# Pacing the Pool engine's gathers and scatters with small memsets, and issuing the edge-feature load earlier on the SP queue

A Trainium2 kernel in raw Bass, reviewed for correctness before it was run.

## The reference

~~~python
import numpy as np
import jax
import jax.numpy as jnp
def _softmax(x, axis=-1):
    return jax.nn.softmax(x, axis=axis)
def _gelu(x):
    return jax.nn.gelu(x, approximate=True)
def _silu(x):
    return jax.nn.silu(x)
def _sigmoid(x):
    return jax.nn.sigmoid(x)
def _layernorm(x, axis=-1, eps=1e-05):
    m = jnp.mean(x, axis=axis, keepdims=True)
    v = jnp.var(x, axis=axis, keepdims=True)
    return (x - m) / jnp.sqrt(v + eps)
def _scatter_add(tgt, idx, src, axis=0):
    return tgt.at[idx].add(src)
def _segment_sum(src, seg, n):
    return jax.ops.segment_sum(src, seg, n)
kernel_name = 'mk_gnn_resnorm_d2_gnn_r64_2f5480'
def setup_inputs(seed: int=0):
    np.random.seed(seed)
    _w = jnp.asarray
    def _rec_inputs():
        import jax
        import jax.numpy as jnp
        _gk = jax.random.key(seed)
        x = -0.0008691 + 1 * jax.random.normal(jax.random.fold_in(_gk, 1), (50000, 128), jnp.float32)
        src = jax.random.randint(jax.random.fold_in(_gk, 2), (12500,), 0, 50000, jnp.int32)
        dst = jax.random.randint(jax.random.fold_in(_gk, 3), (12500,), 0, 50000, jnp.int32)
        _o = jnp.argsort(dst, stable=True)
        src = src[_o]
        dst = dst[_o]
        edge_attr_128 = -8.513e-05 + 0.999844 * jax.random.normal(jax.random.fold_in(_gk, 12), (12500, 128), jnp.float32)
        edge_type_8 = jax.random.randint(jax.random.fold_in(_gk, 14), (12500,), 0, 8, jnp.int32)
        return (x, src, dst, edge_attr_128, edge_type_8)
    x, src, dst, edge_attr_128, edge_type_8 = _rec_inputs()
    def _L0_gnn_setup():
        import jax, jax.numpy as jnp
        import numpy as np
        N_NODES = 10000
        N_EDGES = 10000
        D = 128
        key = jax.random.key(seed)
        ks = jax.random.split(key, 10)
        sc = 1.0 / np.sqrt(D)
        return {'node_features': jax.random.normal(ks[0], (N_NODES, D), jnp.float32), 'edge_features': jax.random.normal(ks[1], (N_EDGES, D), jnp.float32), 'src': jax.random.randint(ks[2], (N_EDGES,), 0, N_NODES), 'dst': jax.random.randint(ks[3], (N_EDGES,), 0, N_NODES), 'W_node': jax.random.normal(ks[4], (D, D), jnp.float32) * sc, 'b_node': jnp.zeros((D,), jnp.float32), 'W_edge': jax.random.normal(ks[5], (D, D), jnp.float32) * sc, 'b_edge': jnp.zeros((D,), jnp.float32), 'W_msg': jax.random.normal(ks[6], (D, D), jnp.float32) * sc, 'b_msg': jnp.zeros((D,), jnp.float32)}
    _L0_gnn_all = _L0_gnn_setup()
    _L0_gnn_in = {k: v for k, v in _L0_gnn_all.items() if k in ('W_node', 'b_node', 'W_edge', 'b_edge', 'W_msg', 'b_msg')}
    del _L0_gnn_all
    def _L1_gnn_setup():
        import jax, jax.numpy as jnp
        import numpy as np
        N_NODES = 50000
        N_EDGES = 500000
        F_DIM = 128
        N_REL = 8
        N_LAYERS = 2
        NEG_SLOPE = 0.2
        def _segment_softmax(logits, seg, num_segments):
            m = jax.ops.segment_max(logits, seg, num_segments=num_segments)
            m = jax.lax.stop_gradient(m)
            e = jnp.exp(logits - m[seg])
            denom = jax.ops.segment_sum(e, seg, num_segments=num_segments)
            return e / (denom[seg] + 1e-16)
        def _rgat_layer(h, src, dst, edge_type, W, q, k, b):
            n = h.shape[0]
            xw = jnp.einsum('nf,rfg->rng', h, W)
            out_j = xw[edge_type, src]
            out_i = xw[edge_type, dst]
            logits = jax.nn.leaky_relu((out_i @ q + out_j @ k)[:, 0], NEG_SLOPE)
            alpha = _segment_softmax(logits, dst, n)
            agg = jax.ops.segment_sum(alpha[:, None] * out_j, dst, num_segments=n)
            return agg + b
        key = jax.random.key(seed)
        ks = jax.random.split(key, 6)
        x = jax.random.normal(ks[0], (N_NODES, F_DIM), dtype=jnp.float32)
        edge_index = jax.random.randint(ks[1], (2, N_EDGES), 0, N_NODES)
        edge_type = jax.random.randint(ks[2], (N_EDGES,), 0, N_REL)
        W = jax.random.normal(ks[3], (N_LAYERS, N_REL, F_DIM, F_DIM), dtype=jnp.float32) * (1.0 / np.sqrt(F_DIM)).astype(np.float32)
        att_q = jax.random.normal(ks[4], (N_LAYERS, F_DIM, 1), dtype=jnp.float32) * 0.1
        att_k = jax.random.normal(ks[5], (N_LAYERS, F_DIM, 1), dtype=jnp.float32) * 0.1
        bias = jnp.zeros((N_LAYERS, F_DIM), dtype=jnp.float32)
        return {'x': x, 'W': W, 'att_q': att_q, 'att_k': att_k, 'bias': bias, 'edge_index': edge_index, 'edge_type': edge_type}
    _L1_gnn_all = _L1_gnn_setup()
    _L1_gnn_in = {k: v for k, v in _L1_gnn_all.items() if k in ('W', 'att_q', 'att_k', 'bias')}
    del _L1_gnn_all
    return {'x': x, 'src': src, 'dst': dst, 'edge_attr_128': edge_attr_128, 'edge_type_8': edge_type_8, 'L0_gnn_W_node': _L0_gnn_in['W_node'], 'L0_gnn_b_node': _L0_gnn_in['b_node'], 'L0_gnn_W_edge': _L0_gnn_in['W_edge'], 'L0_gnn_b_edge': _L0_gnn_in['b_edge'], 'L0_gnn_W_msg': _L0_gnn_in['W_msg'], 'L0_gnn_b_msg': _L0_gnn_in['b_msg'], 'L1_gnn_W': _L1_gnn_in['W'], 'L1_gnn_att_q': _L1_gnn_in['att_q'], 'L1_gnn_att_k': _L1_gnn_in['att_k'], 'L1_gnn_bias': _L1_gnn_in['bias']}
def reference(x, src, dst, edge_attr_128, edge_type_8, L0_gnn_W_node, L0_gnn_b_node, L0_gnn_W_edge, L0_gnn_b_edge, L0_gnn_W_msg, L0_gnn_b_msg, L1_gnn_W, L1_gnn_att_q, L1_gnn_att_k, L1_gnn_bias):
    import jax
    import jax.numpy as jnp
    def _L0_gnn_ref(node_features, edge_features, src, dst, W_node, b_node, W_edge, b_edge, W_msg, b_msg):
        import jax, jax.numpy as jnp
        import numpy as np
        N_NODES = 10000
        N_EDGES = 10000
        D = 128
        h = node_features @ W_node.T + b_node
        e = edge_features @ W_edge.T + b_edge
        msg = h[src] + e
        msg = msg @ W_msg.T + b_msg
        n = node_features.shape[0]
        s = jax.ops.segment_sum(msg, dst, num_segments=n)
        deg = jax.ops.segment_sum(jnp.ones(dst.shape, msg.dtype), dst, num_segments=n)
        return s / jnp.maximum(deg, 1.0)[:, None]
    def _L1_gnn_ref(x, W, att_q, att_k, bias, edge_index, edge_type):
        import jax, jax.numpy as jnp
        import numpy as np
        N_NODES = 50000
        N_EDGES = 500000
        F_DIM = 128
        N_REL = 8
        N_LAYERS = 2
        NEG_SLOPE = 0.2
        def _segment_softmax(logits, seg, num_segments):
            m = jax.ops.segment_max(logits, seg, num_segments=num_segments)
            m = jax.lax.stop_gradient(m)
            e = jnp.exp(logits - m[seg])
            denom = jax.ops.segment_sum(e, seg, num_segments=num_segments)
            return e / (denom[seg] + 1e-16)
        def _rgat_layer(h, src, dst, edge_type, W, q, k, b):
            n = h.shape[0]
            xw = jnp.einsum('nf,rfg->rng', h, W)
            out_j = xw[edge_type, src]
            out_i = xw[edge_type, dst]
            logits = jax.nn.leaky_relu((out_i @ q + out_j @ k)[:, 0], NEG_SLOPE)
            alpha = _segment_softmax(logits, dst, n)
            agg = jax.ops.segment_sum(alpha[:, None] * out_j, dst, num_segments=n)
            return agg + b
        src, dst = (edge_index[0], edge_index[1])
        h = x
        for l in range(W.shape[0]):
            h = _rgat_layer(h, src, dst, edge_type, W[l], att_q[l], att_k[l], bias[l])
            h = jax.nn.relu(h)
        return h
    edge_index = jnp.stack([src, dst])
    x = _layernorm(x + _L0_gnn_ref(x, edge_attr_128, src, dst, L0_gnn_W_node, L0_gnn_b_node, L0_gnn_W_edge, L0_gnn_b_edge, L0_gnn_W_msg, L0_gnn_b_msg), axis=-1)
    x = _layernorm(x + _L1_gnn_ref(x, L1_gnn_W, L1_gnn_att_q, L1_gnn_att_k, L1_gnn_bias, edge_index, edge_type_8), axis=-1)
    return x
_drawn_inputs = setup_inputs
def setup_inputs(seed=0):
    import zlib
    import numpy as np
    out = dict(_drawn_inputs(seed))
    spreads = {'L0_gnn_b_node': (0.0, 0.293),
     'L0_gnn_b_edge': (0.0, 0.289),
     'L0_gnn_b_msg': (0.0, 0.268),
     'L1_gnn_bias': (0.0, 0.1)}
    factors = {'L1_gnn_att_q': 51.166, 'L1_gnn_att_k': 45.233}
    for name, (base, spread) in spreads.items():
        noise = np.random.default_rng([zlib.crc32(name.encode()), seed]).standard_normal(out[name].shape)
        drawn = base * np.exp(spread * noise) if base else spread * noise
        out[name] = jnp.asarray(drawn.astype(out[name].dtype))
    for name, factor in factors.items():
        out[name] = (out[name] * factor).astype(out[name].dtype)
    return out
~~~

## The kernel before

This version passed the check below.

Parts that the change does not touch are left out, as marked.

~~~python
from contextlib import ExitStack
import concourse.bass as bass
from concourse import mybir
ALU = mybir.AluOpType
ACT = mybir.ActivationFunctionType
AX = mybir.AxisListType
F32 = mybir.dt.float32
BF16 = mybir.dt.bfloat16
I32 = mybir.dt.int32
U8 = mybir.dt.uint8
P = 128
EPS = 1e-5
SLOPE = 0.2
BIG = 1.0e30
SKIP = 1.0e6
G = 7
class Tally:
    def __init__(self, eng, sem):
        self.eng, self.sem, self.n = eng, sem, 0
    def of(self, ins):
        ins.then_inc(self.sem, 1)
        self.n += 1
        return ins
    def wait(self, n=None):
        self.eng.wait_ge(self.sem, self.n if n is None else n)
    def step(self, ins):
        self.of(ins)
        self.wait()
def graph_layers(nc, x, src, dst, ea, typ, w_node, b_node, w_edge, b_edge, w_msg, b_msg, w_rel, att_q,
                 att_k, bias, out):
    N, D = x.shape
    E = src.shape[0]
    R = w_rel.shape[1]
    TL = -(-E // P)
    TL += -TL % G
    NG = TL // G
    EP = P * TL
    FULL = E // TL
    REST = E - FULL * TL
    assert D == P and FULL == P - 1 and 0 < REST < TL and TL <= P
    BR = 6
    BC = N // P // BR
    BREM = N - BC * BR * P
    assert BREM <= P and (N // P) % BR == 0
    SLOTS = 4
    K_A = 2
    REST_STEPS = BC + 1 - K_A - 4 * NG
    HEAD = [3, REST_STEPS - 3]
    K_H = [K_A + 2 * NG, K_A + 2 * NG + HEAD[0] + NG]
    K_M = [K_H[j] + HEAD[j] for j in range(2)]
    assert REST_STEPS >= 0 and NG % 2 == 0 and HEAD[0] >= 2
    HOLD, HELD = NG // 2 - 1, NG // 2 + 2
    GD = G * D
    x1_table = nc.dram_tensor("x1_table", (EP, D), F32).ap()
    h1_table = nc.dram_tensor("h1_table", (EP, D), F32).ap()
    src_cols = nc.dram_tensor("src_cols", (TL, P), F32).ap()
    typ_cols = nc.dram_tensor("typ_cols", (TL, P), U8).ap()
    with ExitStack() as ctx:
        def sb(name, shape, dt=F32):
            return ctx.enter_context(nc.sbuf_tensor(name, shape, dt))
        def sem(name):
            return ctx.enter_context(nc.semaphore(name))
        xs = sb("xs", [P, TL, D])
        ysz = sb("ysz", [P, TL + 1, D])
        xd = sb("xd", [P, TL, D])
        work = sb("work", [P, 2, GD])
        stage = sb("stage", [P, SLOTS * BR * D])
        mats = sb("mats", [P, TL * R])
        hot = sb("hot", [P, TL, R], U8)
        tmpk = sb("tmpk", [P, G, R])
        opT = sb("opT", [P, 2, GD])
        typB = sb("typB", [P, TL, P], U8)
        wr = sb("wr", [P, R, D])
        identS = sb("identS", [P, P + 2])
        ones = sb("ones", [P, P])
        carryF = sb("carryF", [P, P])
        carryB = sb("carryB", [P, P])
        bias_row = sb("bias_row", [P, 2, P])
        relu_row = sb("relu_row", [P, 2, P])
        turn = sb("turn", [P, P + 1])
        far = sb("far", [P, P])
        carry = turn[:, 0:P]
        wqk = sb("wqk", [P, 2, R, 2])
        qk = sb("qk", [P, 2, 2])
        bcol = sb("bcol", [P, 4])
        first = sb("first", [P, 1])
        epsc = sb("epsc", [P, 1])
        srcI = sb("srcI", [P, TL], I32)
        dstI = sb("dstI", [P, TL], I32)
        dstG = sb("dstG", [P, TL], I32)
        outI = sb("outI", [P, TL], I32)
        posI = sb("posI", [P, TL], I32)
        cols = {n: sb("c_" + n, [P, TL]) for n in
                ("same", "next", "pre", "suf", "rcp", "typ", "src1", "lg", "fm", "m", "t0")}
        colbf = sb("colbf", [P, 2, TL + 1], BF16)
        st = sb("st", [P, 2, 2 * BR, 6])
        sm = sb("sm", [P, 2, 2 * BR, 2])
        df = sb("df", [P, 2, 2 * BR])
        sd = sb("sd", [P, 2, 2 * BR])
        rs = sb("rs", [P, 2, 2 * BR])
        nm = sb("nm", [P, 2, 2 * BR])
        st7 = sb("st7", [P, G, 6])
        sm7 = sb("sm7", [P, G, 2])
        df7 = sb("df7", [P, G])
        sd7 = sb("sd7", [P, G])
        rs7 = sb("rs7", [P, 2, G])
        nm7 = sb("nm7", [P, 2, G])
        ps_y = ctx.enter_context(nc.psum_tensor("ps_y", [P, 2, 1024], F32))
        ps_t = ctx.enter_context(nc.psum_tensor("ps_t", [P, 1024], F32))
        ps_k = ctx.enter_context(nc.psum_tensor("ps_k", [P, 512], F32))
        ps_s = ctx.enter_context(nc.psum_tensor("ps_s", [P, 512], F32))
        ident = identS[:, 1:P + 1]
        ys = ysz[:, 1:TL + 1, :]
        same, nxt, pre, suf, rcp = (cols[n] for n in ("same", "next", "pre", "suf", "rcp"))
        typF, src1, lg, fm, mx, t0 = (cols[n] for n in ("typ", "src1", "lg", "fm", "m", "t0"))
        scr = xd[:, 0:16, :].rearrange("p a b -> p (a b)")
        prevI, nextI, typI, aboveI, diffI, lowI, dstF, srcF = (
            scr[:, j * P:j * P + TL].bitcast(I32) if j < 6 else scr[:, j * P:j * P + TL] for j in range(8))
        diags = scr[:, 8 * P:10 * P]
        spread = xd[:, 52:55, :].rearrange("p a b -> p (a b)")
        w_sm = scr[:, 10 * P:13 * P].rearrange("p (a b) -> p a b", a=3)
        w_mT = scr[:, 13 * P:14 * P]
        b_rep = scr[:, 14 * P:15 * P]
        bm_row = scr[:, 15 * P:16 * P]
        colsT = xd[:, 16:18, :].rearrange("p a b -> p (a b)")
        typT8 = xd[:, 18, 0:P // 4].bitcast(U8)
        wT = xd[:, 20:36, :]
        w_all = xd[:, 36:52, :]
        m_node, m_edge, c_row, sel0 = (mats[:, n * P:(n + 1) * P] for n in range(4))
        q8 = mats[:].rearrange("p (t r) -> p t r", r=R)
        srcB = work[:, 0, :]
        stepT = work[:, 1, 0:GD // 2].bitcast(BF16)
        hits = work[:, 1, GD // 2:GD // 2 + G * TL // 2].bitcast(BF16).rearrange("p (t c) -> p t c", c=TL)
        def slot(c):
            b = c % SLOTS
            return stage[:, b * BR * D:(b + 1) * BR * D].rearrange("p (r d) -> p r d", d=D)
        def grp(t, g):
            return t[:, bass.ds(g * G, G), :] if not isinstance(g, int) else t[:, g * G:g * G + G, :]
        def grpc(t, g):
            return t[:, bass.ds(g * G, G)] if not isinstance(g, int) else t[:, g * G:g * G + G]
        def row_of(t, c):
            return t[:, bass.ds(c, 1), :].rearrange("p a d -> p (a d)") if not isinstance(c, int) else t[:, c, :]
        def at(t, c):
            return t[:, bass.ds(c, 1)] if not isinstance(c, int) else t[:, c:c + 1]
        def wide(ap, n):
            return ap.unsqueeze(2).to_broadcast([ap.shape[0], ap.shape[1], n])
        def mid(ap, n):
            return ap.unsqueeze(1).to_broadcast([ap.shape[0], n, ap.shape[1]])
        idx_in = sem("idx_in"); par_in = sem("par_in"); w_diff = sem("w_diff"); ea_in = sem("ea_in"); w0_in = sem("w0_in"); w1_in = sem("w1_in")
        cols_out = sem("cols_out"); typB_in = sem("typB_in"); srcB_in = sem("srcB_in")
        bulk_in = [sem(f"bulk_in{b}") for b in range(SLOTS)]
        bulk_out = [sem(f"bulk_out{b}") for b in range(SLOTS)]
        xs_in = [[sem(f"xs_in{j}{u}") for u in range(2)] for j in range(3)]
        xd_in = [sem(f"xd_in{u}") for u in range(2)]
        tab_out = [[sem(f"tab_out{j}{u}") for u in range(2)] for j in range(2)]
        rows_out = sem("rows_out")
        consts = sem("consts"); fills = sem("fills"); idx_f = sem("idx_f"); idx_T = sem("idx_T"); idx_Tsb = sem("idx_Tsb")
        diag_r = sem("diag_r"); diag_p = sem("diag_p")
        wmT_p = sem("wmT_p"); wmT_s = sem("wmT_s"); wrT_p = sem("wrT_p"); wrT_s = sem("wrT_s")
        brep_r = sem("brep_r"); mix_p = sem("mix_p"); mix_s = sem("mix_s"); c_r = sem("c_r"); wqk_p = sem("wqk_p"); wqk_s = sem("wqk_s")
        prol_d = sem("prol_d")
        pro = sem("dve_steps")
        b_sum = sem("b_sum"); b_sd = sem("b_sd"); b_rs = sem("b_rs"); b_norm1 = sem("b_norm1"); b_norm2 = sem("b_norm2")
        a_T = sem("a_T"); a_Ts = sem("a_Ts"); a_msg = sem("a_msg"); a_ys = sem("a_ys")
        a_sum = sem("a_sum"); a_sd = sem("a_sd"); a_rs = sem("a_rs"); a_norm = sem("a_norm"); a_scan = sem("a_scan")
        p_step = sem("p_step"); p_row = sem("p_row"); p_ready = sem("p_ready")
        cy_in = sem("cy_in"); cy_ps = sem("cy_ps")
        f_sum = [sem(f"f_sum{j}") for j in range(3)]; f_sd = [sem(f"f_sd{j}") for j in range(3)]
        f_rs = [sem(f"f_rs{j}") for j in range(3)]; f_rows = [sem(f"f_rows{j}") for j in range(3)]
        f_T = [sem(f"f_T{j}") for j in range(2)]; f_Ts = [sem(f"f_Ts{j}") for j in range(2)]
        f_q = [sem(f"f_q{j}") for j in range(2)]; f_qs = [sem(f"f_qs{j}") for j in range(2)]
        m_T = [sem(f"m_T{j}") for j in range(2)]; m_Ts = [sem(f"m_Ts{j}") for j in range(2)]
        m_k = [sem(f"m_k{j}") for j in range(2)]; m_ks = [sem(f"m_ks{j}") for j in range(2)]
        m_mask = [sem(f"m_mask{j}") for j in range(2)]; m_used = [sem(f"m_used{j}") for j in range(2)]
        m_ys = [sem(f"m_ys{j}") for j in range(2)]
        s_arg = [sem(f"s_arg{j}") for j in range(2)]; s_exp = [sem(f"s_exp{j}") for j in range(2)]; s_alpha = [sem(f"s_alpha{j}") for j in range(2)]
        n_y = [sem(f"n_y{j}") for j in range(2)]
        refill = sem("refill")
        x_bulk = x[0:BC * BR * P].rearrange("(p r) d -> p r d", p=P)
        o_bulk = out[0:BC * BR * P].rearrange("(p r) d -> p r d", p=P)
        x1_rows = x1_table.rearrange("(p t) d -> p t d", p=P)
        h1_rows = h1_table.rearrange("(p t) d -> p t d", p=P)
        tables = [(x1_table, x1_rows), (h1_table, h1_rows)]
        def flat(v, a, n):
            return v[a:a + n]
        def load_cols(eng, dest, v, s):
            for lo, hi in WHOLE:
                eng.dma_start(dest[lo:hi, :], v[lo * TL:hi * TL].rearrange("(p t) -> p t", t=TL)).then_inc(s, 16)
            eng.dma_start(dest[FULL:P, 0:REST], v[FULL * TL:E].rearrange("(a t) -> a t", a=1)).then_inc(s, 16)
        WHOLE = ((0, 112), (112, FULL))
        N_IDX = 19
        N_PAR = 13
        block = ctx.enter_context(nc.Block())
        @block.sync
        def _(sp):
            load_cols(sp, srcI, src, idx_in)
            sp.dma_start(srcI[FULL:P, REST:TL], src[0:TL - REST].rearrange("(a t) -> a t", a=1)).then_inc(idx_in, 16)
            load_cols(sp, typI, typ, idx_in)
            sp.dma_start(typI[FULL:P, REST:TL], typ[0:TL - REST].rearrange("(a t) -> a t", a=1)).then_inc(idx_in, 16)
            sp.wait_ge(fills, 4)
            load_cols(sp, dstI, dst, idx_in)
            sp.dma_start(prevI[0:1, 1:TL], dst[0:TL - 1].rearrange("(a t) -> a t", a=1)).then_inc(idx_in, 16)
            sp.dma_start(prevI[1:FULL, :], dst[TL - 1:FULL * TL - 1].rearrange("(p t) -> p t", t=TL)).then_inc(idx_in, 16)
            sp.dma_start(prevI[FULL:P, 0:REST], dst[FULL * TL - 1:E - 1].rearrange("(a t) -> a t", a=1)).then_inc(idx_in, 16)
            for lo, hi in WHOLE:
                sp.dma_start(nextI[lo:hi, :], dst[lo * TL + 1:hi * TL + 1].rearrange("(p t) -> p t", t=TL)).then_inc(idx_in, 16)
            sp.dma_start(nextI[FULL:P, 0:REST - 1], dst[FULL * TL + 1:E].rearrange("(a t) -> a t", a=1)).then_inc(idx_in, 16)
            for lo, hi in WHOLE:
                sp.dma_start(aboveI[lo + 1:hi + 1, :], dst[lo * TL:hi * TL].rearrange("(p t) -> p t", t=TL)).then_inc(idx_in, 16)
            for c in range(SLOTS):
                sp.dma_start(slot(c), x_bulk[:, c * BR:(c + 1) * BR, :]).then_inc(bulk_in[c], 16)
            sp.dma_start(w_sm[:, 0, :], w_msg).then_inc(par_in, 16)
            sp.dma_start(w_sm[:, 1, :], w_node).then_inc(par_in, 16)
            sp.dma_start(w_sm[:, 2, :], w_edge).then_inc(par_in, 16)
            sp.dma_start(bcol[:, 0:1], b_node.unsqueeze(1)).then_inc(par_in, 16)
            sp.dma_start(bcol[:, 1:2], b_edge.unsqueeze(1)).then_inc(par_in, 16)
            sp.dma_start(bm_row, b_msg.unsqueeze(0).to_broadcast([P, D])).then_inc(par_in, 16)
            sp.dma_start(bias_row[:, 0, :], bias[0:1, :].to_broadcast([P, D])).then_inc(par_in, 16)
            sp.dma_start(bias_row[:, 1, :], bias[1:2, :].to_broadcast([P, D])).then_inc(par_in, 16)
            for j in range(2):
                sp.dma_start(qk[:, j, 0:1], att_q[j]).then_inc(par_in, 16)
                sp.dma_start(qk[:, j, 1:2], att_k[j]).then_inc(par_in, 16)
            sp.dma_start(w_all, w_rel.rearrange("l r f g -> f (l r) g")).then_inc(par_in, 16)
            sp.dma_start(wr[:], w_rel[0].rearrange("r f g -> f r g")).then_inc(w0_in, 16)
            sp.wait_ge(idx_Tsb, 2)
            sp.dma_start(src_cols, colsT[0:TL, 0:P]).then_inc(cols_out, 16)
            sp.dma_start(typ_cols, typT8[0:TL, :]).then_inc(cols_out, 16)
            sp.wait_ge(cols_out, 32)
            src_flat = src_cols.rearrange("t q -> (t q)").unsqueeze(0)
            def src_spread(g):
                part = src_flat[:, g * G * P:(g + 1) * G * P] if isinstance(g, int) else src_flat[:, bass.ds(g * (G * P), G * P)]
                sp.dma_start(srcB, part.to_broadcast([P, G * P])).then_inc(srcB_in, 16)
            src_spread(0)
            sp.dma_start(typB[:].rearrange("p t q -> p (t q)"),
                         typ_cols.rearrange("t q -> (t q)").unsqueeze(0).to_broadcast([P, EP])).then_inc(typB_in, 16)
            for lo, hi in WHOLE:
                sp.dma_start(ys[lo:hi, :, :], ea[lo * TL:hi * TL].rearrange("(p t) d -> p t d", t=TL)).then_inc(ea_in, 16)
            sp.dma_start(ys[FULL:P, 0:REST, :], ea[FULL * TL:E].unsqueeze(0)).then_inc(ea_in, 16)
            sp.dma_start(ys[FULL:P, REST:TL, :], ea[0:TL - REST].unsqueeze(0)).then_inc(ea_in, 16)
            def bulk_step(k, kb):
                b = (kb - 1) % SLOTS
                sp.wait_ge(b_norm2, k)
                sp.dma_start(o_bulk[:, bass.ds((k - 1) * BR, BR), :] if not isinstance(k, int) else
                             o_bulk[:, (k - 1) * BR:k * BR, :], slot(b)).then_inc(bulk_out[b], 16)
                if isinstance(k, int) and k + SLOTS - 1 > BC:
                    return
                sp.wait_ge(bulk_out[b], (k - 1 - b) * (16 // SLOTS) + 16)
                if isinstance(k, int) and k + SLOTS - 1 == BC:
                    sp.dma_start(slot(b)[0:BREM, 0, :], x[BC * BR * P:N]).then_inc(bulk_in[b], 16)
                    return
                c = k + SLOTS - 1
                sp.dma_start(slot(b), x_bulk[:, bass.ds(c * BR, BR), :] if not isinstance(k, int) else
                             x_bulk[:, c * BR:(c + 1) * BR, :]).then_inc(bulk_in[b], 16)
            def bulk_steps(k0, n):
                turns = (n - SLOTS - 1) // SLOTS if k0 + n > BC - SLOTS else n // SLOTS
                with sp.Fori(0, turns) as i:
                    for q in range(SLOTS):
                        bulk_step(i * SLOTS + (k0 + q), (k0 + q) % SLOTS)
                for k in range(k0 + turns * SLOTS, k0 + n):
                    bulk_step(k, k % SLOTS)
            for k in range(1, K_A):
                bulk_step(k, k % SLOTS)
            with sp.Fori(0, NG // 2 - 1) as i:
                for u in range(2):
                    sp.wait_ge(p_step, i * 2 + (u + 1))
                    src_spread(i * 2 + (u + 1))
                    for q in range(2 * u, 2 * u + 2):
                        bulk_step(i * SLOTS + (K_A + q), (K_A + q) % SLOTS)
            sp.wait_ge(p_step, NG - 1)
            src_spread(NG - 1)
            for k in range(K_A + 2 * NG - SLOTS, K_A + 2 * NG):
                bulk_step(k, k % SLOTS)
            for j in range(2):
                rows, buf = tables[j][1], (xd, ys)[j]
                if j == 1:
                    sp.wait_ge(m_used[0], NG * (R - 1) + 2)
                    sp.dma_start(wr[:], w_rel[1].rearrange("r f g -> f r g")).then_inc(w1_in, 16)
                with sp.Fori(0, NG // 2) as i:
                    for u in range(2):
                        sp.wait_ge(f_rows[j], i * 2 + (u + 1))
                        sp.dma_start(grp(rows, i * 2 + u), grp(buf, i * 2 + u)).then_inc(tab_out[j][u], 16)
                bulk_steps(K_H[j], HEAD[j] + NG)
            sp.wait_ge(b_norm2, BC + 1)
            sp.dma_start(out[BC * BR * P:N], slot(BC)[0:BREM, 0, :]).then_inc(bulk_out[BC % SLOTS], 16)
        @block.gpsimd
        def _(pool):
            nc.gpsimd.memset(prevI, -1).then_inc(fills, 1)
            nc.gpsimd.memset(nextI, -1).then_inc(fills, 1)
            nc.gpsimd.memset(aboveI, -1).then_inc(fills, 1)
            nc.gpsimd.memset(dstI[:], N).then_inc(fills, 1)
            nc.gpsimd.memset(ones[:], 1.0).then_inc(consts, 1)
            nc.gpsimd.memset(epsc[:], EPS).then_inc(consts, 1)
            nc.gpsimd.memset(identS[:], 0.0).then_inc(consts, 1)
            nc.gpsimd.memset(sel0, 0.0).then_inc(consts, 1)
            nc.gpsimd.memset(turn[:], 0.0).then_inc(consts, 1)
            pool.wait_ge(consts, 5)
            nc.gpsimd.affine_select(out=identS[:], in_=identS[:], compare_op=ALU.not_equal, fill=1.0, base=1,
                                    pattern=[[-1, P + 2]], channel_multiplier=1).then_inc(consts, 1)
            nc.gpsimd.affine_select(out=sel0, in_=sel0, compare_op=ALU.not_equal, fill=1.0, base=0,
                                    pattern=[[0, P]], channel_multiplier=1).then_inc(consts, 1)
            def gather(buf, table, idx, sems, bound, ready=None):
                for g in range(NG):
                    u = g % 2
                    if g >= 2:
                        pool.wait_ge(sems[u], 16 * G * (g // 2))
                    if ready:
                        pool.wait_ge(ready, g + 1)
                    for t in range(g * G, g * G + G):
                        extra = {} if bound is None else dict(bounds_check=bound, oob_is_err=False)
                        nc.gpsimd.indirect_dma_start(
                            out=buf[:, t, :], out_offset=None, in_=table,
                            in_offset=bass.IndirectOffsetOnAxis(ap=idx[:, t:t + 1], axis=0), **extra).then_inc(sems[u], 16)
            pool.wait_ge(idx_in, 16 * N_IDX)
            gather(xs, x, srcI, xs_in[0], None)
            pool.wait_ge(prol_d, 1)
            pool.wait_ge(cols_out, 32)
            pool.wait_ge(mix_s, 2)
            pool.wait_ge(wqk_p, 1)
            gather(xd, x, dstG, xd_in, None)
            for j in range(2):
                pool.wait_ge(p_ready, 1)
                if j == 1:
                    for g in range(NG):
                        pool.wait_ge(m_T[0], g + 1)
                        nc.gpsimd.tensor_copy(grp(xs, g), mid(relu_row[:, 0, :], G)).then_inc(refill, 1)
                for u in range(2):
                    pool.wait_ge(tab_out[j][u], 16 * NG // 2)
                gather(xs, tables[j][0], posI, xs_in[j + 1], EP - 1, ready=(a_norm, refill)[j])
            for b in range(SLOTS):
                pool.wait_ge(bulk_out[b], 16 * len(range(b, BC + 1, SLOTS)))
            for g in range(NG):
                pool.wait_ge(f_rows[2], g + 1)
                for t in range(g * G, g * G + G):
                    nc.gpsimd.indirect_dma_start(
                        out=out, out_offset=bass.IndirectOffsetOnAxis(ap=outI[:, t:t + 1], axis=0),
                        in_=xd[:, t, :], in_offset=None, bounds_check=N - 1, oob_is_err=False).then_inc(rows_out, 16)
            pool.wait_ge(rows_out, 16 * TL)
        @block.tensor
        def _(pe):
            pe.wait_ge(consts, 7)
            pe.wait_ge(idx_f, 1)
            pe.transpose(ps_s[0:TL, 0:P], srcF, ident)
            pe.transpose(ps_s[0:TL, P:2 * P], typF[:], ident).then_inc(idx_T, 1)
            pe.wait_ge(par_in, 16 * N_PAR)
            pe.transpose(ps_t[:, 0:P], w_sm[:, 0, :], ident).then_inc(wmT_p, 1)
            for a in range(2 * R):
                mm = pe.transpose(ps_y[:, a // R, a % R * P:(a % R + 1) * P], w_all[:, a, :], ident)
            mm.then_inc(wrT_p, 1)
            pe.wait_ge(diag_r, 1)
            pe.wait_ge(idx_Tsb, 2)
            pe.matmul(ps_s[:, 2 * P:4 * P], ones[:], diags, start=True, stop=True).then_inc(diag_p, 1)
            pe.wait_ge(wmT_s, 1)
            pe.matmul(ps_t[:, P:2 * P], w_sm[:, 1, :], w_mT, start=True, stop=True)
            pe.matmul(ps_t[:, 2 * P:3 * P], w_sm[:, 2, :], w_mT, start=True, stop=True)
            pe.wait_ge(brep_r, 1)
            pe.matmul(ps_t[:, 3 * P:4 * P], b_rep, w_mT, start=True, stop=True).then_inc(mix_p, 1)
            pe.wait_ge(wrT_s, 1)
            for a in range(2 * R):
                mm = pe.matmul(ps_k[:, 2 * a:2 * a + 2], wT[:, a, :], qk[:, a // R, :], start=True, stop=True)
            mm.then_inc(wqk_p, 1)
            pe.wait_ge(mix_s, 2)
            pe.wait_ge(c_r, 1)
            pe.wait_ge(ea_in, 64)
            for g in range(NG):
                pe.wait_ge(p_step, g + 1)
                for t in range(G):
                    o = ps_y[:, 1, t * P:t * P + TL + 1]
                    pe.matmul(o, stepT[:, t * P:(t + 1) * P], colbf[:, 0, :], start=True, stop=False)
                    mm = pe.matmul(o, stepT[:, t * P:(t + 1) * P], colbf[:, 1, :], start=False, stop=True)
                mm.then_inc(p_row, 1)
                u = g % 2
                pe.wait_ge(xs_in[0][u], (g // 2 + 1) * (16 * G))
                pe.wait_ge(a_Ts, g * 2 + 1)
                for t in range(G):
                    mm = pe.transpose(ps_t[:, t * P:(t + 1) * P], row_of(xs, g * G + t), ident)
                mm.then_inc(a_T, 1)
                pe.wait_ge(a_Ts, g * 2 + 2)
                for t in range(G):
                    mm = pe.transpose(ps_t[:, t * P:(t + 1) * P], row_of(ys, g * G + t), ident)
                mm.then_inc(a_T, 1)
                pe.wait_ge(a_Ts, g * 2 + 3)
                pe.wait_ge(a_ys, g + 1)
                for t in range(G):
                    o = ps_y[:, 0, t * P:(t + 1) * P]
                    pe.matmul(o, opT[:, 0, t * P:(t + 1) * P], m_node, start=True, stop=False)
                    pe.matmul(o, opT[:, 1, t * P:(t + 1) * P], m_edge, start=False, stop=False)
                    mm = pe.matmul(o, sel0, c_row, start=False, stop=True)
                mm.then_inc(a_msg, 1)
            uses = [0]
            def carry_product(mat, rhs, n):
                uses[0] += 1
                pe.wait_ge(cy_in, uses[0])
                pe.matmul(ps_s[:, 0:n], mat, rhs, start=True, stop=True).then_inc(cy_ps, 1)
            def carry_turn():
                uses[0] += 1
                pe.wait_ge(cy_in, uses[0])
                pe.transpose(ps_s[:, 0:P], turn[:, 0:P], ident).then_inc(cy_ps, 1)
            def node_scores(j):
                buf = (xd, ys)[j]
                for g in range(NG):
                    u = g % 2
                    pe.wait_ge(f_rows[j], g + 1)
                    pe.wait_ge(f_Ts[j], g + 1)
                    for t in range(G):
                        mm = pe.transpose(ps_t[:, t * P:(t + 1) * P], row_of(buf, g * G + t), ident)
                    mm.then_inc(f_T[j], 1)
                    pe.wait_ge(f_Ts[j], g + 2)
                    pe.wait_ge(f_qs[j], g + 1)
                    for t in range(G):
                        mm = pe.matmul(ps_k[:, t * R:(t + 1) * R], opT[:, u, t * P:(t + 1) * P], wqk[:, j, :, 0],
                                       start=True, stop=True)
                    mm.then_inc(f_q[j], 1)
            def relation_products(j):
                pe.wait_ge(w_diff, j + 1)
                def turn_rows(g, u, rows_in):
                    pe.wait_ge(xs_in[j + 1][u], rows_in)
                    pe.wait_ge(m_Ts[j], g + 1)
                    for t in range(G):
                        mm = pe.transpose(ps_t[:, t * P:(t + 1) * P], row_of(xs, g * G + t), ident)
                    mm.then_inc(m_T[j], 1)
                def key_scores(g, u):
                    pe.wait_ge(m_Ts[j], g + 2)
                    pe.wait_ge(m_ks[j], g + 1)
                    for t in range(G):
                        mm = pe.matmul(ps_k[:, t * R:(t + 1) * R], opT[:, u, t * P:(t + 1) * P],
                                       wqk[:, j, :, 1], start=True, stop=True)
                    mm.then_inc(m_k[j], 1)
                def products(g, u):
                    pe.wait_ge(m_ys[j], g + 1)
                    for r in range(R):
                        n = g * (R - 1) + r - 1
                        if r:
                            pe.wait_ge(m_mask[j], n + 1 + 2 * (R - 1))
                        for t in range(G):
                            rows = (work[:, n % 2, :] if r else opT[:, u, :])[:, t * P:(t + 1) * P]
                            mm = pe.matmul(ps_y[:, u, t * P:(t + 1) * P], rows, wr[:, r, :],
                                           start=(r == 0 and t % 4 == 0), stop=(r == R - 1),
                                           skip_group_check=True)
                        if r:
                            mm.then_inc(m_used[j], 1)
                pe.sem_inc(m_used[j], 2)
                turn_rows(0, 0, 16 * G)
                key_scores(0, 0)
                for g in range(NG):
                    u = g % 2
                    if g < NG - 1:
# ... lines 447 to 452 left out
            carry_product(carryF[:], t0[:, TL - 1:TL], 1)
            carry_product(carryF[:], ys[:, TL - 1, :], P)
            node_scores(0)
            for j in range(2):
# ... lines 457 to 461 left out
                carry_product(carryB[:], rcp[:, 0:1], 1)
                carry_product(carryF[:], ys[:, TL - 1, :], P)
                if j == 0:
                    node_scores(1)
        @block.scalar
        def _(act):
# ... lines 468 to 490 left out
            def bulk_sd(k, kb, first=True, second=True):
                h, lo, hi = kb % 2, 0 if first else BR, 2 * BR if second else BR
                act.wait_ge(b_sum, k + 1)
                a.activation(sd[:, h, lo:hi], df[:, h, lo:hi], ACT.Sqrt, bias=epsc[:, 0:1], scale=1.0 / D).then_inc(b_sd, 1)
            def bulk_norms(k, kb, first=True, second=True):
                h = kb % 2
                act.wait_ge(b_rs, k + 1)
                for half, c, s_ in ((0, kb, b_norm1), (1, kb - 1, b_norm2)):
                    if not (first, second)[half]:
                        continue
                    for r in range(BR):
                        n = half * BR + r
                        ins = a.activation(slot(c)[:, r, :], slot(c)[:, r, :], ACT.Identity,
                                           bias=nm[:, h, n:n + 1], scale=rs[:, h, n:n + 1])
# ... lines 505 to 514 left out
            for i in range(NG // 2):
                for u in range(2):
# ... lines 517 to 530 left out
                    bulk_sd(kB, bB)
                    out_of_psum(grp(ys, g).rearrange("p a b -> p (a b)"), ps_y[:, 0, 0:GD], a_msg, g + 1, a_ys)
                    bulk_norms(kB, bB)
            def query_rows_out(j, g, u):
# ... lines 535 to 556 left out
            for j in range(2):
# ... lines 558 to 560 left out
                def products_out(g, u):
                    out_of_psum(grp(ys, g).rearrange("p a b -> p (a b)"), ps_y[:, u, 0:GD],
                                m_used[j], (g + 1) * (R - 1) + 2, m_ys[j])
                def group(g, q, k):
# ... lines 565 to 584 left out
                for g in range(NG):
                    for t in range(G):
                        ins = a.activation(row_of(ys, g * G + t), row_of(ys, g * G + t), ACT.Copy, scale=at(lg, g * G + t))
                    ins.then_inc(n_y[j], 1)
                if j == 0:
                    for g in range(NG):
                        act.wait_ge(f_sum[1], g + 1)
                        a.activation(grp(ys, g), grp(ys, g), ACT.Relu).then_inc(f_rows[1], 1)
                        if g % 3 and g < NG - 1:
                            n = g // 3 * 2 + g % 3 - 1
# ... lines 595 to 612 left out
        def _(dve):
            v = nc.vector
            T = Tally(dve, pro)
            STT, TT, TS = v.scalar_tensor_tensor, v.tensor_tensor, v.tensor_scalar
# ... lines 617 to 675 left out
            def bulk_second(k, kb, rows=range(BR)):
                for r in rows:
                    if r == 0:
                        T.wait()
                    T.of(v.bn_stats(st[:, kb % 2, BR + r, :], slot(kb - 1)[:, r, :]))
            def bulk_sums(k, kb, lo=0, hi=2 * BR):
                h = kb % 2
                T.wait()
                sums(st[:, h, lo:hi, :], sm[:, h, lo:hi, :], df[:, h, lo:hi]).then_inc(b_sum, 1)
            def bulk_scales(k, kb, lo=0, hi=2 * BR):
                h = kb % 2
                dve.wait_ge(b_sd, k + 1)
                scales(sd[:, h, lo:hi], sm[:, h, lo:hi, :], rs[:, h, lo:hi], nm[:, h, lo:hi]).then_inc(b_rs, 1)
            def bulk_statistics(k, kb, first=True, second=True):
                if first:
# ... lines 691 to 709 left out
            def scan_rows(g, between=lambda t: None):
                for t in range(G):
                    c = g * G + t
                    T.of(STT(row_of(ys, c), row_of(ysz, c), at(same, c), row_of(ys, c), ALU.mult, ALU.add))
                    summed = T.n
                    between(t)
# ... lines 716 to 794 left out
            def whole_sums(g):
                for t in range(G):
                    c = g * G + t
                    T.of(STT(row_of(ys, c), carry, at(pre, c), row_of(ys, c), ALU.mult, ALU.add))
                T.wait()
            def row_scales(j, g):
                dve.wait_ge(f_sd[j], g + 1)
                scales(sd7[:], sm7[:], rs7[:, g % 2, :], nm7[:, g % 2, :]).then_inc(f_rs[j], 1)
            for g in range(NG):
                whole_sums(g)
                dve.wait_ge(xd_in[g % 2], (g // 2 + 1) * (16 * G))
                for t in range(G):
                    c = g * G + t
                    T.of(STT(row_of(xd, c), row_of(ys, c), at(rcp, c), row_of(xd, c), ALU.mult, ALU.add))
                if g:
                    row_scales(0, g - 1)
# ... lines 811 to 814 left out
            for j in range(2):
# ... lines 816 to 895 left out
                for g in range(NG):
                    whole_sums(g)
                    ins = TT(grp(ys, g), grp(ys, g), mid(bias_row[:, j, :], G), ALU.add)
                    if j == 0:
                        ins.then_inc(f_sum[1], 1)
# ... lines 901 to 904 left out
                    T.wait()
                    T.step(STT(grp(xd, g), grp(ys, g), 0.0, grp(xd, g), ALU.max, ALU.add))
                    stats7(xd, g)
                    sums(st7[:], sm7[:], df7[:]).then_inc(f_sum[2], 1)
                if j == 1:
                    row_scales(2, NG - 1)
_INS = ['x', 'src', 'dst', 'edge_attr_128', 'edge_type_8', 'L0_gnn_W_node', 'L0_gnn_b_node', 'L0_gnn_W_edge',
        'L0_gnn_b_edge', 'L0_gnn_W_msg', 'L0_gnn_b_msg', 'L1_gnn_W', 'L1_gnn_att_q', 'L1_gnn_att_k', 'L1_gnn_bias']
def kernel(**inputs):
# ... lines 914 to 918 left out
    for name in _INS:
        a = np.ascontiguousarray(inputs[name])
        arrays[f"in_{name}"] = a
        args.append(nc.dram_tensor(f"in_{name}", a.shape, mybir.dt.from_np(a.dtype), kind="ExternalInput").ap())
    args.append(nc.dram_tensor("out_0", inputs["x"].shape, F32, kind="ExternalOutput").ap())
# ... lines 924 to 927 left out
~~~

## The change

The edge features `ea` are loaded into `ys` before SP waits for the transposed index columns, so the largest prologue load overlaps the index work. The Pool engine now rests after each group of seven indirect DMAs by clearing a small scratch tile `pause` several times. This spaces out the gathers and the final scatter so that other DMA traffic gets through. The rests are chained on a semaphore of their own and touch no data of the computation.

~~~diff
--- before.py
+++ after.py
@@ -50,8 +50,9 @@
     K_M = [K_H[j] + HEAD[j] for j in range(2)]
     assert REST_STEPS >= 0 and NG % 2 == 0 and HEAD[0] >= 2
     HOLD, HELD = NG // 2 - 1, NG // 2 + 2
     GD = G * D
+    PAUSE = 224
     x1_table = nc.dram_tensor("x1_table", (EP, D), F32).ap()
     h1_table = nc.dram_tensor("h1_table", (EP, D), F32).ap()
     src_cols = nc.dram_tensor("src_cols", (TL, P), F32).ap()
     typ_cols = nc.dram_tensor("typ_cols", (TL, P), U8).ap()
@@ -60,8 +61,9 @@
             return ctx.enter_context(nc.sbuf_tensor(name, shape, dt))
         def sem(name):
             return ctx.enter_context(nc.semaphore(name))
         xs = sb("xs", [P, TL, D])
+        pause = sb("pause", [P, PAUSE], U8)
         ysz = sb("ysz", [P, TL + 1, D])
         xd = sb("xd", [P, TL, D])
         work = sb("work", [P, 2, GD])
         stage = sb("stage", [P, SLOTS * BR * D])
@@ -152,9 +154,9 @@
         bulk_out = [sem(f"bulk_out{b}") for b in range(SLOTS)]
         xs_in = [[sem(f"xs_in{j}{u}") for u in range(2)] for j in range(3)]
         xd_in = [sem(f"xd_in{u}") for u in range(2)]
         tab_out = [[sem(f"tab_out{j}{u}") for u in range(2)] for j in range(2)]
-        rows_out = sem("rows_out")
+        rows_out = sem("rows_out"); rested = sem("rested")
         consts = sem("consts"); fills = sem("fills"); idx_f = sem("idx_f"); idx_T = sem("idx_T"); idx_Tsb = sem("idx_Tsb")
         diag_r = sem("diag_r"); diag_p = sem("diag_p")
         wmT_p = sem("wmT_p"); wmT_s = sem("wmT_s"); wrT_p = sem("wrT_p"); wrT_s = sem("wrT_s")
         brep_r = sem("brep_r"); mix_p = sem("mix_p"); mix_s = sem("mix_s"); c_r = sem("c_r"); wqk_p = sem("wqk_p"); wqk_s = sem("wqk_s")
@@ -221,8 +223,12 @@
                 sp.dma_start(qk[:, j, 0:1], att_q[j]).then_inc(par_in, 16)
                 sp.dma_start(qk[:, j, 1:2], att_k[j]).then_inc(par_in, 16)
             sp.dma_start(w_all, w_rel.rearrange("l r f g -> f (l r) g")).then_inc(par_in, 16)
             sp.dma_start(wr[:], w_rel[0].rearrange("r f g -> f r g")).then_inc(w0_in, 16)
+            for lo, hi in WHOLE:
+                sp.dma_start(ys[lo:hi, :, :], ea[lo * TL:hi * TL].rearrange("(p t) d -> p t d", t=TL)).then_inc(ea_in, 16)
+            sp.dma_start(ys[FULL:P, 0:REST, :], ea[FULL * TL:E].unsqueeze(0)).then_inc(ea_in, 16)
+            sp.dma_start(ys[FULL:P, REST:TL, :], ea[0:TL - REST].unsqueeze(0)).then_inc(ea_in, 16)
             sp.wait_ge(idx_Tsb, 2)
             sp.dma_start(src_cols, colsT[0:TL, 0:P]).then_inc(cols_out, 16)
             sp.dma_start(typ_cols, typT8[0:TL, :]).then_inc(cols_out, 16)
             sp.wait_ge(cols_out, 32)
@@ -232,12 +238,8 @@
                 sp.dma_start(srcB, part.to_broadcast([P, G * P])).then_inc(srcB_in, 16)
             src_spread(0)
             sp.dma_start(typB[:].rearrange("p t q -> p (t q)"),
                          typ_cols.rearrange("t q -> (t q)").unsqueeze(0).to_broadcast([P, EP])).then_inc(typB_in, 16)
-            for lo, hi in WHOLE:
-                sp.dma_start(ys[lo:hi, :, :], ea[lo * TL:hi * TL].rearrange("(p t) d -> p t d", t=TL)).then_inc(ea_in, 16)
-            sp.dma_start(ys[FULL:P, 0:REST, :], ea[FULL * TL:E].unsqueeze(0)).then_inc(ea_in, 16)
-            sp.dma_start(ys[FULL:P, REST:TL, :], ea[0:TL - REST].unsqueeze(0)).then_inc(ea_in, 16)
             def bulk_step(k, kb):
                 b = (kb - 1) % SLOTS
                 sp.wait_ge(b_norm2, k)
                 sp.dma_start(o_bulk[:, bass.ds((k - 1) * BR, BR), :] if not isinstance(k, int) else
@@ -297,8 +299,15 @@
             nc.gpsimd.affine_select(out=identS[:], in_=identS[:], compare_op=ALU.not_equal, fill=1.0, base=1,
                                     pattern=[[-1, P + 2]], channel_multiplier=1).then_inc(consts, 1)
             nc.gpsimd.affine_select(out=sel0, in_=sel0, compare_op=ALU.not_equal, fill=1.0, base=0,
                                     pattern=[[0, P]], channel_multiplier=1).then_inc(consts, 1)
+            rests = [0]
+            def rest():
+                for half in range(2):
+                    if rests[0]:
+                        pool.wait_ge(rested, rests[0])
+                    nc.gpsimd.memset(pause[:], 0).then_inc(rested, 1)
+                    rests[0] += 1
             def gather(buf, table, idx, sems, bound, ready=None):
                 for g in range(NG):
                     u = g % 2
                     if g >= 2:
@@ -309,8 +318,10 @@
                         extra = {} if bound is None else dict(bounds_check=bound, oob_is_err=False)
                         nc.gpsimd.indirect_dma_start(
                             out=buf[:, t, :], out_offset=None, in_=table,
                             in_offset=bass.IndirectOffsetOnAxis(ap=idx[:, t:t + 1], axis=0), **extra).then_inc(sems[u], 16)
+                    for t in range(G):
+                        rest()
             pool.wait_ge(idx_in, 16 * N_IDX)
             gather(xs, x, srcI, xs_in[0], None)
             pool.wait_ge(prol_d, 1)
             pool.wait_ge(cols_out, 32)
@@ -333,8 +344,10 @@
                 for t in range(g * G, g * G + G):
                     nc.gpsimd.indirect_dma_start(
                         out=out, out_offset=bass.IndirectOffsetOnAxis(ap=outI[:, t:t + 1], axis=0),
                         in_=xd[:, t, :], in_offset=None, bounds_check=N - 1, oob_is_err=False).then_inc(rows_out, 16)
+                for t in range(G):
+                    rest()
             pool.wait_ge(rows_out, 16 * TL)
         @block.tensor
         def _(pe):
             pe.wait_ge(consts, 7)
~~~

## The check

The check is the build for the chip, then a run in the instruction-level simulator with its race detector on. The run must end, and the outputs must be finite and agree with the reference within bounds. The ways it can end:

A. it passes
B. a data race: two accesses to the same memory (SBUF, PSUM or DRAM) that nothing orders, a PSUM bank conflict among them
C. a semaphore race: a wait that different increments can meet, or an increment or clear that is not ordered with a wait and can change what the wait sees
D. deadlock or hang: instructions wait on each other for ever, whether the build finds the cycle, the simulator stops, or the run times out
E. NaN or inf turns up in an output or on the way
F. wrong values: finite, but they differ from the reference by more than the check allows
G. a read of memory that was never written or still holds another tile's data, or an access out of bounds
H. the build refuses the kernel: no space, an operand or instruction that the hardware rules do not allow, or a check of the builder such as low-precision accumulation
I. the chip stops the program with an error

## The review, before the run

**Sizes.** E = 12500 gives TL = 98, NG = 14, FULL = 127 and REST = 54. N = 50000 gives BC = 65 and BREM = 80.

**SBUF space.** `pause` adds 224 bytes per partition.
- `xs`, `ysz` and `xd` take 50176 + 50688 + 50176 = 151040. With `work`, `stage`, `mats`, `opT`, `typB`, `wr` and the small tiles, the old total is 211960 bytes.
- The Trainium skill's SBUF page gives about 208 KiB usable, which is 212992 bytes. The new raw total is 212184.
- If each tensor is padded to 32 bytes, the old total is 212576. 224 is seven times 32, so the new total is 212800, leaving very little room. Padding to 64 bytes would already have refused the old version.
- It fits, but closely. A 448-byte tile would not fit under the padded count, which explains the two halves.

**Write after write on `pause`.** Every memset after the first is preceded by `pool.wait_ge(rested, rests[0])`, and `rests[0]` is then exactly the number of memsets issued. The Trainium skill's GPSIMD page says consecutive Pool instructions are not a barrier between cores. The wait covers that even for the same bytes. Nothing reads `pause`, so there is no uninitialised read.

**Semaphore `rested`.**
- It has one producer and one waiter, both on Pool.
- Each wait needs all increments issued so far, so no other set of increments can meet it.
- There are four gathers and one scatter, each with 98 rests of two memsets, so the final value is 980. `rows_out` already reaches 1568.
- The last increment has no wait, but no later access depends on it.
- The kernel's own semaphores go from 111 to 112.

**Deadlock.** A rest waits only on an earlier Pool memset, which has no other dependency. The group waits `16 * G * (g // 2)`, `ready` and `tab_out` are unchanged. Pool runs later, but no engine must act before a rest for that rest to finish. The count is a Python list over unrolled loops, so no runtime loop repeats a stale wait value.

**Earlier `ea` load.**
- The same four DMAs move as a block. `ea_in` still reaches 64, and PE still has `pe.wait_ge(ea_in, 64)` before its first read of `ys`.
- Row 127 is covered by 0:54 and 54:98, so all of `ys` is written.
- The load no longer follows `sp.wait_ge(idx_Tsb, 2)` or `sp.wait_ge(cols_out, 32)`. It therefore matters whether anything touches `ys` earlier.
- Every prologue scratch view shown lies elsewhere. `scr`, `diags`, `w_sm`, `colsT`, `typT8`, `wT`, `w_all` and `spread` are in `xd`; `m_node` to `sel0` are in `mats`; `srcB`, `stepT` and `hits` are in `work`.
- The zero row is `ysz[:, 0, :]`, outside `ys`.
- SP's wait on `idx_Tsb` depends on index loads and transposes, not on `ea`, so no cycle appears. `src_cols` merely queues behind a larger transfer.

**Later writes to `ys`.** ACT's `out_of_psum(grp(ys, g)...)` waits on `a_msg`. PE increments `a_msg` after its `ea_in` wait and after its transposes of `ys`, so ACT stays ordered after the load.

**Gathers.** The indirect DMAs, index tiles, bounds and double semaphores are unchanged. The added waits can only strengthen the order. The uint8 memset of zero is an ordinary Pool instruction into SBUF, with no PSUM operand.

**Numerics.** No arithmetic changes.

**Least trusted place.** This is the moved `ea` load, because part of the DVE and ACT prologue is not shown. A full memset of `ysz`, or scratch use of `ys` there, would now race. The named scratch views and the separate zero row speak against it. The SBUF margin comes second.

Chances: A 0.89, B 0.04, C 0.01, D 0.01, E 0.005, F 0.01, G 0.005, H 0.025, I 0.005.

Forecast: A

## The result

The version passed the check. It also gave the right result on a Trainium2 chip.

## An earlier try

An earlier version of this change failed with a data race:

~~~text
RaceCondition: Single-core race (core 0)
WRITE(pause) without proper synchronization with prior op WRITE(pause) which is Pool instruction #24, but this WRITE is only synchronized with Pool instructions through #13.
Prior Instruction I-579 :  PL Memset out=[dt.uint8@pause_set:[[224, 128], [1, 224]]] mode=Const constant=0 
Current Instruction I-580 :  PL Memset out=[dt.uint8@pause_set:[[224, 128], [1, 224]]] mode=Const constant=0 
~~~

From that version to this one:

~~~diff
--- before.py
+++ after.py
@@ -149,19 +149,19 @@
         def mid(ap, n):
             return ap.unsqueeze(1).to_broadcast([ap.shape[0], n, ap.shape[1]])
         idx_in = sem("idx_in"); par_in = sem("par_in"); w_diff = sem("w_diff"); ea_in = sem("ea_in"); w0_in = sem("w0_in"); w1_in = sem("w1_in")
         cols_out = sem("cols_out"); typB_in = sem("typB_in"); srcB_in = sem("srcB_in")
         bulk_in = [sem(f"bulk_in{b}") for b in range(SLOTS)]
         bulk_out = [sem(f"bulk_out{b}") for b in range(SLOTS)]
         xs_in = [[sem(f"xs_in{j}{u}") for u in range(2)] for j in range(3)]
         xd_in = [sem(f"xd_in{u}") for u in range(2)]
         tab_out = [[sem(f"tab_out{j}{u}") for u in range(2)] for j in range(2)]
-        rows_out = sem("rows_out")
+        rows_out = sem("rows_out"); rested = sem("rested")
         consts = sem("consts"); fills = sem("fills"); idx_f = sem("idx_f"); idx_T = sem("idx_T"); idx_Tsb = sem("idx_Tsb")
         diag_r = sem("diag_r"); diag_p = sem("diag_p")
         wmT_p = sem("wmT_p"); wmT_s = sem("wmT_s"); wrT_p = sem("wrT_p"); wrT_s = sem("wrT_s")
         brep_r = sem("brep_r"); mix_p = sem("mix_p"); mix_s = sem("mix_s"); c_r = sem("c_r"); wqk_p = sem("wqk_p"); wqk_s = sem("wqk_s")
         prol_d = sem("prol_d")
         pro = sem("dve_steps")
         b_sum = sem("b_sum"); b_sd = sem("b_sd"); b_rs = sem("b_rs"); b_norm1 = sem("b_norm1"); b_norm2 = sem("b_norm2")
         a_T = sem("a_T"); a_Ts = sem("a_Ts"); a_msg = sem("a_msg"); a_ys = sem("a_ys")
         a_sum = sem("a_sum"); a_sd = sem("a_sd"); a_rs = sem("a_rs"); a_norm = sem("a_norm"); a_scan = sem("a_scan")
@@ -294,33 +294,39 @@
             nc.gpsimd.memset(epsc[:], EPS).then_inc(consts, 1)
             nc.gpsimd.memset(identS[:], 0.0).then_inc(consts, 1)
             nc.gpsimd.memset(sel0, 0.0).then_inc(consts, 1)
             nc.gpsimd.memset(turn[:], 0.0).then_inc(consts, 1)
             pool.wait_ge(consts, 5)
             nc.gpsimd.affine_select(out=identS[:], in_=identS[:], compare_op=ALU.not_equal, fill=1.0, base=1,
                                     pattern=[[-1, P + 2]], channel_multiplier=1).then_inc(consts, 1)
             nc.gpsimd.affine_select(out=sel0, in_=sel0, compare_op=ALU.not_equal, fill=1.0, base=0,
                                     pattern=[[0, P]], channel_multiplier=1).then_inc(consts, 1)
+            rests = [0]
+            def rest():
+                for half in range(2):
+                    if rests[0]:
+                        pool.wait_ge(rested, rests[0])
+                    nc.gpsimd.memset(pause[:], 0).then_inc(rested, 1)
+                    rests[0] += 1
             def gather(buf, table, idx, sems, bound, ready=None):
                 for g in range(NG):
                     u = g % 2
                     if g >= 2:
                         pool.wait_ge(sems[u], 16 * G * (g // 2))
                     if ready:
                         pool.wait_ge(ready, g + 1)
                     for t in range(g * G, g * G + G):
                         extra = {} if bound is None else dict(bounds_check=bound, oob_is_err=False)
                         nc.gpsimd.indirect_dma_start(
                             out=buf[:, t, :], out_offset=None, in_=table,
                             in_offset=bass.IndirectOffsetOnAxis(ap=idx[:, t:t + 1], axis=0), **extra).then_inc(sems[u], 16)
                     for t in range(G):
-                        nc.gpsimd.memset(pause[:], 0)
-                        nc.gpsimd.memset(pause[:], 0)
+                        rest()
             pool.wait_ge(idx_in, 16 * N_IDX)
             gather(xs, x, srcI, xs_in[0], None)
             pool.wait_ge(prol_d, 1)
             pool.wait_ge(cols_out, 32)
             pool.wait_ge(mix_s, 2)
             pool.wait_ge(wqk_p, 1)
             gather(xd, x, dstG, xd_in, None)
             for j in range(2):
                 pool.wait_ge(p_ready, 1)
@@ -334,20 +340,19 @@
             for b in range(SLOTS):
                 pool.wait_ge(bulk_out[b], 16 * len(range(b, BC + 1, SLOTS)))
             for g in range(NG):
                 pool.wait_ge(f_rows[2], g + 1)
                 for t in range(g * G, g * G + G):
                     nc.gpsimd.indirect_dma_start(
                         out=out, out_offset=bass.IndirectOffsetOnAxis(ap=outI[:, t:t + 1], axis=0),
                         in_=xd[:, t, :], in_offset=None, bounds_check=N - 1, oob_is_err=False).then_inc(rows_out, 16)
                 for t in range(G):
-                    nc.gpsimd.memset(pause[:], 0)
-                    nc.gpsimd.memset(pause[:], 0)
+                    rest()
             pool.wait_ge(rows_out, 16 * TL)
         @block.tensor
         def _(pe):
             pe.wait_ge(consts, 7)
             pe.wait_ge(idx_f, 1)
             pe.transpose(ps_s[0:TL, 0:P], srcF, ident)
             pe.transpose(ps_s[0:TL, P:2 * P], typF[:], ident).then_inc(idx_T, 1)
             pe.wait_ge(par_in, 16 * N_PAR)
             pe.transpose(ps_t[:, 0:P], w_sm[:, 0, :], ident).then_inc(wmT_p, 1)
~~~

## Which parts matter

Each of these was run through the same check:

- the change without its part at lines 236 to 239 (from `for lo, hi in WHOLE:`) of the kernel before: failed with a data race ("RaceCondition: Single-core race (core 0) / WRITE(ysz) without proper synchronization with prior op WRITE(ysz) that updates ea_in to 16, but this WRITE only waited on ea_in >= 0. Both are SDMA packets (numbered per (queue, engine) ring, over the whole run, in the order their producers registered them): prior is packets on HWDGE queue of SP (qSPDynamicHW) engines 0,1,2,3,4,5,6,7,8,9,10,11,12,13,14,15 (#36 on engine 0); current is packets on HWDGE queue of SP (qSPDynamicHW) engines 0,1,2,3,4,5,6,7,8,9,10,11,12,13,14,15 (#44 on engine 0): same ring (engine 0")

## Why

**The chained memsets.** All rests write the same 224 bytes per partition of `pause`. What orders them is the pair `pool.wait_ge(rested, rests[0])` and `nc.gpsimd.memset(pause[:], 0).then_inc(rested, 1)`. The counter `rests[0]` grows with every memset, so each wait asks for exactly the number already issued.

The earlier try settles that the check needs this. It had two bare memsets per turn with neither increment nor wait. The detector reported a write of `pause` after a write of `pause`, both "PL Memset", the later one ordered only "through #13" while the earlier was Pool instruction #24. Program order on one engine did not count as ordering, even though both write the same constant and nothing reads it. From that try to this one, the printed diff adds only the semaphore, the counter `rests`, the helper `rest()` and its two calls in place of the bare memsets.

**The count over all calls.** `rests` is created once in the Pool block, before `gather` is defined, and both users share it. Four gathers and one scatter each make 14 × 7 = 98 rests of two memsets, 980 in all. The loops are Python loops, so every wait value is a fresh constant. Setting the counter back to zero in each `gather` would make later waits ask for values long passed and lose the ordering (not run). Counting on `consts` instead would mix these increments with the ones behind `pe.wait_ge(consts, 7)` (not run).

**No new cycle.** A rest waits only for an earlier Pool memset, which stands before it in Pool's code and waits for no other engine. The waits that Pool already had keep their places and values.

**The moved load.** The four DMAs from `ea` still fill all 98 rows of `ys` on every partition, partition 127 in the two pieces 0:54 and 54:98. They raise `ea_in` by 64. PE still waits `pe.wait_ge(ea_in, 64)` before it transposes `ys`. ACT's first printed write to `ys` stands behind `a_msg`, which PE raises later. The load now goes out before `sp.wait_ge(idx_Tsb, 2)`. That is safe only if no earlier use of `ys` is left unordered with the load. The visible prologue scratch views lie in `xd`, `mats` and `work`, and the clean run closes the question for the lines left out.

**The removal at the old place.** The run that kept lines 236 to 239 as well had two copies of the load and failed with a data race on `ysz`. The second copy's write had waited on `ea_in` only for 0, while the first copy's write was the one that takes `ea_in` to 16. The two were on the same ring, and that gave no order. This agrees with the Trainium skill's page "DMA: Bandwidth & Descriptors", by which only the completion semaphore orders two DMAs. Behind that first failure, 128 increments would also have faced a wait for 64; the tool text printed does not get that far.

**Space.** The listed tensors sum to 212184 bytes per partition with `pause`, against about 208 KiB, and the build accepted them. How the allocator pads was not shown, so the exact spare room is not known.

**Not settled.** No timings are shown, so whether the rests or the earlier load help is open. Neither half of the change was run alone: the two failing runs, with the doubled load and with the unchained memsets, each held both halves.

## On a chip

This version also gave the right result on a Trainium2 chip, so its correctness there rests on that reported run and not on the simulator alone. What stays open is whether the memsets really space the indirect DMAs out in time and what they cost, since nothing shown gives a timing.

## The review in hindsight

The forecast of A was right. Two steps decided it. The first was checking that every "memset after the first is preceded by" its wait and that the counter equals the memsets issued. That is the very point on which the earlier try failed. The second was asking what could touch `ys` now that the load no longer follows the waits on `idx_Tsb` and `cols_out`, and going through the scratch views by name.

There are two small flaws. The review supported the chain with the rule that Pool instructions are no barrier between cores, but that rule concerns reading partitions another core wrote. Here each core rewrites its own share, so the stricter reason is that the race detector wants two writes to the same bytes ordered. The remark that the SBUF margin "explains the two halves" rests on an assumed padding that nothing confirms.

The review treated the move as a block and confirmed that `ea_in` still reaches 64. It did not say what would happen if the old copy had stayed, which the left-out run shows to be a race.

## What to carry to other kernels

A memset used only to spend time still writes memory. If it rewrites one scratch tile, chain each write to the one before with a semaphore, even on one engine and even when the value never changes. When a DMA is moved earlier, make sure that the old copy is gone, because a second write to the same tile on the same ring is unordered without a wait. Then check, on every engine, each access to the destination that the skipped waits used to order against the DMA.
